# A change to a kernel

A Trainium2 kernel in raw Bass. Each change is traced through the code before it is run; then its result is given, and at the end why.

## The inputs

From the reference program:

~~~python
kernel_name = 'mk_flamingo_gated_d1_seqx_r4_0a0707'
~~~

The reference program's inputs, by name, type and shape:

~~~text
x: float32 [4, 1024, 256]
ctx_768: float32 [4, 154, 192]
mask_BxS2_bk0: bool [4, 154]
g_xattn: float32 [1]
g_ffn: float32 [1]
L0_xattn_W_q: float32 [256, 512]
L0_xattn_W_k: float32 [192, 512]
L0_xattn_W_v: float32 [192, 512]
L0_xattn_W_o: float32 [512, 256]
L0_xattn_b_o: float32 [256]
L0_ffn_gate_w: float32 [32, 256]
L0_ffn_e_bias: float32 [32]
L0_ffn_up_w: float32 [32, 128, 256]
L0_ffn_down_w: float32 [32, 256, 128]
L0_ffn_shared_up_w: float32 [512, 256]
L0_ffn_shared_down_w: float32 [256, 512]
~~~

## The kernel

This version passes the check below. Parts that the changes do not touch are left out, as marked.

~~~python
from contextlib import ExitStack
import concourse.bass as bass
from concourse import mybir
F32 = mybir.dt.float32
BF16 = mybir.dt.bfloat16
I32 = mybir.dt.int32
U32 = mybir.dt.uint32
U8 = mybir.dt.uint8
ALU = mybir.AluOpType
ACT = mybir.ActivationFunctionType
AX_X = mybir.AxisListType.X
P = 128
EPS = 1e-5
BIG = 3.0e38
MASKED = 2.0 ** 100
RSQRT_MAGIC = 1597463007.0
ROUTED_SCALE = 2.5
N_TOK, D = 4096, 256
NB, J = 4, 154
NH, DH, INNER = 8, 64, 512
KC, MC = D // P, INNER // P
NE, NG, GE, TOPG, TOPK = 32, 8, 4, 4, 6
NT = N_TOK // P
TB = 4
NBLK = NT // TB
JP = 160
NCH = NH * JP // P
N_WIN = 8
BANK_H = (3, 2, 3)
BANK_0 = (0, 3, 5)
HALVES = ((0, 4), (1, 5), (2, 6), (3, 7))
REGION = N_TOK + P
N_TILES = 224
N_PAIRS = N_TILES // 2
DUMMY = NE * REGION
WIN = P + J + P
V_SIZE = N_WIN * P
V_AT = NT * D
K_AT = V_AT + NB * V_SIZE
PROB_AT = K_AT + MC * NB * J
Q_AT = PROB_AT + NCH * P
ATT_AT = Q_AT + MC * P
TAIL = NE * 512
RING_BANKS = (0, 1, 2, 3, 4, 5, 7)
FIRST_Q = 11
HEAD_ORDER = ((0, 0), (1, 1), (0, 1), (1, 2), (2, 2), (3, 3), (2, 3), (3, 4), (4, 5), (5, 6), (4, 6), (5, 7), (6, 7),
              (7, 8), (6, 8), (7, 9))
# ... lines 48 to 54 stand in the diff
ROW_0 = DUMMY - TOPK * N_TOK
EARLY, EARLY_PAIRS, XT_EARLY = 8, 8, 6
SEG_END = (EARLY, EARLY, 12, 16, 20, 24, 28, 30, 31, NT)
NSEG = len(SEG_END)
NTAB = -(-NSEG // 4)
C_ALL = C_UP + 4 * NTAB
TABLES = [(4 * a, min(4, NSEG - 4 * a) * NE) for a in range(NTAB)]
DONE = [-(-((TOPK * P * t + NE * (P - 1)) // P) // 2) for t in SEG_END[:-1]]
assert (TOPK * P * EARLY - NE * (P - 1)) // P >= 2 * EARLY_PAIRS
PART_READY = {0: DONE[1], 8: DONE[2], 12: DONE[3], 16: DONE[4], 20: DONE[5], 24: DONE[6]}
PART_LOAD = {DONE[1] + 5 + 12 * t // 5: t for t in range(24)}
PART_LOAD.update({DONE[6] + 5 + 2 * i: 24 + i for i in range(4)})
STORED = sum(p + 13 < N_PAIRS for p in PART_LOAD)
N_EARLY, N_LAST = len(PART_LOAD), NT - SEG_END[6]
ROWS_T, UP, DOWN = 1, 3, 5
LATE = [(i, s) for i in range(FULL, NBLK) for s in range(8) if i >= GAP or s >= 4][:-TB]
SHARED_STEP = {1 + 27 * k // 7: task for k, task in enumerate(LATE)}
def flamingo_block(nc, x, x_t, ctx_t, mask, g_xattn, g_ffn, w_q, w_k, w_v, w_o, b_o, gate_t, e_bias,
                   w_sh, w_moe, consts, out):
    x_tiles = x.rearrange("(t p) d -> p t d", p=P)
    out_tiles = out.rearrange("(t p) d -> t p d", p=P)
    rows = nc.dram_tensor("routed_rows", [DUMMY + NE * P + P, ROW], F32, kind="Internal").ap()
    parts = nc.dram_tensor("token_parts", [TOPK * N_TOK + N_TILES * P, D], F32, kind="Internal").ap()
    part_tiles = parts[0:TOPK * N_TOK, :].rearrange("(t p k) d -> t p (k d)", p=P, k=TOPK)
    with ExitStack() as ctx:
        def sb(name, shape, dt):
            return ctx.enter_context(nc.sbuf_tensor(name, shape, dt))
# ... lines 82 to 84 left out
        x_all = sb("x_all", [P, NT, D], F32)
        big = sb("big", [P, TAIL + 4 * TB * P + TB * ROW + 432], F32)
        xt_in = big[:, 0:V_AT].rearrange("p (t c n) -> p t c n", t=NT, c=KC)
        v_all = [big[:, V_AT + b * V_SIZE:V_AT + (b + 1) * V_SIZE] for b in range(NB)]
# ... lines 89 to 95 left out
        cst = sb("cst", [P, C_ALL], F32)
        ident = cst[:, C_EYE:C_EYE + P]
        iota_e = cst[:, C_IOTA:C_IOTA + NE]
        base_e = cst[:, C_BASE:C_BASE + NE]
        iota_t = cst[:, C_TILE:C_TILE + N_TILES]
        bias_e = sb("bias_e", [P, NE], F32)
        bias_o = sb("bias_o", [P, D], F32)
        gates = sb("gates", [P, 2], F32)
        tanh_g = sb("tanh_g", [P, 2], F32)
        tri_bf = sb("tri_bf", [P, P], BF16)
        ones_bf = sb("ones_bf", [P, P], BF16)
        pad_row = sb("pad_row", [P, ROW], F32)
# ... lines 108 to 110 left out
        nwt = sb("nwt", [P, 3, NT], F32)
        st2 = sb("st2", [P, 6], F32)
        mask_bf = sb("mask_bf", [P, NB, J], BF16)
        mv2 = sb("mv2", [P, 2 * TB, 2], F32)
        rstd2 = sb("rstd2", [P, TB], F32)
        x_n1 = sb("x_n1", [P, 2, D], F32)
        x1t = sb("x1t", [P, KC, P], F32)
        mean_w = x1t[:, 1, :]
        q_t = [big[:, Q_AT:ATT_AT].rearrange("p (m n) -> p m n", m=MC),
               x_n1[:, :, :].rearrange("p a d -> p (a d)").rearrange("p (m n) -> p m n", m=MC)]
        x_n2 = sb("x_n2", [P, 8, ROW], F32)
        mid = sb("mid", [P, 12 * ROW + 2 * 1024], F32)
        ring = mid[:, 0:12 * ROW].rearrange("p (r j d) -> p r j d", r=6, j=2)
        hid = sb("hid", [P, 2, 4, TB * P], F32)
        h_late = hid[:, 1, :, :]
        h_odd = big[:, TAIL:TAIL + 4 * TB * P].rearrange("p (s n) -> p s n", s=4)
        h_shared = [h_late, h_odd] * 3 + [h_late, h_late]
        x_n2b = big[:, TAIL + 4 * TB * P:TAIL + 4 * TB * P + TB * ROW].rearrange("p (t d) -> p t d", t=TB)
        hid_0 = hid[:, 0, :, :].rearrange("p s n -> p (s n)")
        att = sb("att", [P, 3 * NCH * P], F32)
        prob = [att[:, 0:NCH * P], att[:, NCH * P:2 * NCH * P], big[:, PROB_AT:Q_AT]]
# ... lines 132 to 139 stand in the diff
        sums = big[:, 0:N_LAST * TOPK * D].rearrange("p (r k d) -> p r k d", r=N_LAST, k=TOPK)
        parts_sb = [a.rearrange("p (k d) -> p k d", k=TOPK) for a in (
            big[:, TAIL:TAIL + TOPK * D], big[:, TAIL + TOPK * D:TAIL + 2 * TOPK * D],
            x_n2[:, :, :].rearrange("p t d -> p (t d)")[:, 0:TOPK * D])]
        nmax = sb("nmax", [P, 2, NH], F32)
        esum = sb("esum", [P, 2, NH], F32)
        rsum = sb("rsum", [P, 2, NH], F32)
        exp_t = sb("exp_t", [P, P], F32)
        score = sb("score", [P, TB, NE], F32)
        biased = sb("biased", [P, TB, NE], F32)
        mx = sb("mx", [P, TB, 16], F32)
        mn = sb("mn", [P, TB, 16], F32)
        grp = sb("grp", [P, 4, TB, NG], F32)
        best = sb("best", [P, TB, 8], F32)
        group_2 = sb("group_2", [P, TB, 12], F32)
# ... lines 155 to 171 stand in the diff
        run_d = sb("run_d", [P, NE], F32)
        run_h = sb("run_h", [P, NE], F32)
# ... lines 174 to 192 stand in the diff
        skip = sb("skip", [P, NTAB], F32)
        row_i = sb("row_i", [1, N_TILES], I32)
        exp_i = sb("exp_i", [1, N_TILES], I32)
        end_i = sb("end_i", [1, NE], I32)
        flat = hid[:, :, :, :].rearrange("p a s n -> p (a s n)")
        wk, wv, wq, wo = [flat[:, i * 1024:(i + 1) * 1024].rearrange("p (c n) -> p c n", c=n)
                          for i, n in enumerate((2, 2, KC, MC))]
        ctx_w = mid[:, 0:2 * NB * WIN].rearrange("p (c b w) -> p c b w", c=2, b=NB)
        s_x = [sem(f"x_loaded_{i}") for i in range(4)]
        s_xt = [sem(f"x_t_loaded_{i}") for i in range(4)]
        s_wk = sem("key_weights_loaded")
        s_wv = sem("value_weights_loaded")
        s_ctx = [sem(f"context_loaded_{i}") for i in range(2)]
        s_wq = sem("query_weights_loaded")
        s_wo = sem("output_weights_loaded")
        s_wm = sem("query_weights_mean_psum")
        s_wc = sem("query_weights_centred")
        s_const = sem("constants_loaded")
        s_mrow = sem("mask_row_loaded")
        s_sh = sem("shared_weights_loaded")
        s_we = [sem(f"expert_weights_loaded_{i}") for i in range(3)]
# ... lines 214 to 251 left out
        s_sel = sem("selection_ready")
        s_rk = sem("rank_psum")
        s_rkr = sem("rank_taken")
        s_slot = sem("slots_ready")
# ... lines 256 to 270 left out
        s_pick = sem("row_weights_ready")
# ... lines 272 to 279 left out
        def normed_blk(b):
            return norm_sets[b % 3 if b < NBLK - 1 else 3]
        def normed(t):
            return normed_blk(t // TB)[:, t % TB, :]
        def xt(p):
            return xt_early[p % 2] if p < XT_EARLY else xt_late[:, p % 2, :]
        block = ctx.enter_context(nc.Block())
        def map_groups():
            for b in range(0, NB, 2):
# ... lines 289 to 297 left out
        def _(sp):
# ... lines 299 to 312 left out
            sp.dma_start(rows[DUMMY:DUMMY + NE * P, :].rearrange("(t p) d -> p t d", p=P),
                         pad_row[:].unsqueeze(1).broadcast_to([P, NE, ROW])).then_inc(s_zf, 16)
# ... lines 315 to 321 left out
            regs = [[sp.alloc_register(f"sp_row_{i}_{j}") for j in range(4)] for i in range(4)]
            for q in range(NE // 4):
                sp.load(regs[q % 4], end_i[0:1, 4 * q:4 * q + 4])
                for j in range(4):
                    at = sp.snap(regs[q % 4][j], min_val=0, max_val=DUMMY)
                    sp.dma_start(rows[bass.ds(at, P), :], pad_row[:]).then_inc(s_zf, 16)
# ... lines 328 to 331 left out
            def load_rows(p):
                if p % 2 == 0:
                    sp.load(regs[p // 2 % 4], row_i[0:1, 2 * p:2 * p + 4])
                if p >= 6:
                    sp.wait_ge(s_step, ROWS_T + p - 6)
                    sp.wait_ge(s_pick, (p - 6) // 2 + 1)
                for j in range(2):
                    at = sp.snap(regs[p // 2 % 4][p % 2 * 2 + j], min_val=0, max_val=DUMMY + NE * P)
                    sp.dma_start(ring[:, p % 6, j, :], rows[bass.ds(at, P), :]).then_inc(s_ld[p % 6], 16)
# ... lines 341 to 363 left out
        def _(pool):
            for c in range(2):
                nc.gpsimd.memset(ctx_w[:, c, :, 0:P], 0.0)
                nc.gpsimd.memset(ctx_w[:, c, :, P + J:WIN], 0.0)
            for r in range(3):
                nc.gpsimd.memset(prob[r].rearrange("p (h j) -> p h j", h=NH)[:, :, J:JP], 0.0)
            nc.gpsimd.memset(pad_row[:], 0.0)
            for r in range(3):
                nc.gpsimd.memset(norm_sets[r][:, :, R_BASE:ROW], 0.0)
# ... lines 373 to 375 left out
            nc.gpsimd.memset(mean_w, 1.0 / D)
# ... lines 377 to 383 left out
            def normalise(T):
                pool.wait_ge(s_rs, T + 1)
                p3 = prob[T % 3].rearrange("p (h j) -> p h j", h=NH)[:, :, 0:J]
                nc.gpsimd.tensor_tensor(p3, p3, rsum[:, T % 2, :].unsqueeze(2).broadcast_to([P, NH, J]),
                                        ALU.mult).then_inc(s_pn, 1)
# ... lines 389 to 396 left out
            def scatter(i):
                t, k = i // TOPK, i % TOPK
                if t % TB == 0 and k == 0:
                    pool.wait_ge(s_slot, t // TB + 1)
                nc.gpsimd.indirect_dma_start(
                    rows, bass.IndirectOffsetOnAxis(ap=slots[:, t, k:k + 1], axis=0), normed(t), None
# ... lines 403 to 418 left out
            for p in range(N_PAIRS):
                pool.wait_ge(s_ey[p % 2], p // 2 + 1)
                pool.wait_ge(s_step, min(DOWN + p + 1, N_PAIRS + 4))
                for j in range(2):
                    nc.gpsimd.indirect_dma_start(
                        parts, bass.IndirectOffsetOnAxis(ap=place[:, p // 2 % 8, p % 2 * 2 + j:p % 2 * 2 + j + 1], axis=0),
                        y_sb[p % 8][:, j * D:(j + 1) * D], None,
                        bounds_check=bound, oob_is_err=False).then_inc(s_ys[p % 8], 16)
        @block.scalar
        def _(act):
            A = nc.scalar
            for b in range(0, NB, 2):
                for c in range(2):
                    act.dma_start(ctx_w[:, c, b:b + 2, P:P + J],
                                  ctx_t[:, c, b * J:(b + 2) * J].rearrange("p (b j) -> p b j", b=2)).then_inc(s_ctx[b // 2], 16)
            act.dma_start(gates[:, 0:1], g_xattn.partition_broadcast(P)).then_inc(s_const, 16)
            act.dma_start(gates[:, 1:2], g_ffn.partition_broadcast(P)).then_inc(s_const, 16)
            act.dma_start(cst[:], consts).then_inc(s_const, 16)
# ... lines 437 to 439 left out
            act.dma_start(mask_u8, mask.rearrange("b j -> (b j)").partition_broadcast(P)).then_inc(s_mrow, 16)
            act.wait_ge(s_const, 16 * 6)
            A.activation(tanh_g[:], gates[:], ACT.Tanh).then_inc(s_tanh, 1)
# ... lines 443 to 446 left out
            for g, (kind, b, n) in enumerate(groups):
# ... lines 448 to 453 left out
                if g == 8:
                    act.wait_ge(s_wo, 16)
                    A.activation(wo, wo, ACT.Copy, scale=tanh_g[:, 0:1]).then_inc(s_wos, 1)
                if kind == "k":
                    A.activation(k_all[:, n, 2 * b * J:2 * (b + 1) * J], ps[:, bank, 0:2 * J], ACT.Copy,
                                 scale=DH ** -0.5).then_inc(s_ma, 1)
                else:
                    A.activation(v_all[b][:, 512 * n:512 * n + 512], ps[:, bank, :], ACT.Copy).then_inc(s_ma, 1)
            def exps(T, q):
# ... lines 463 to 466 left out
                for i in range(BANK_H[q]):
                    h = BANK_0[q] + i
                    ins = A.activation(prob[T % 3][:, h * JP:h * JP + J], ps[:, q, i * J:(i + 1) * J], ACT.Exp,
                                       bias=nmax[:, T % 2, h:h + 1], scale=rstd1[:, T:T + 1], accum_out=esum[:, T % 2, h:h + 1])
                ins.then_inc(s_exp, 1)
            def normalise(T):
                act.wait_ge(s_rs, T + 1)
                for h in range(NH):
                    p1 = prob[T % 3][:, h * JP:h * JP + J]
                    ins = A.activation(p1, p1, ACT.Copy, scale=rsum[:, T % 2, h:h + 1])
# ... lines 477 to 509 left out
            def logits_exp(b):
# ... lines 511 to 513 left out
                A.activation(exp_t[:], ps[:, 5, 0:P], ACT.Exp, scale=-1.0).then_inc(s_le, 1)
# ... lines 515 to 548 left out
                if p == XT_EARLY:
                    act.wait_ge(s_sca[1], 16 * 24 * 3)
                A.activation(xt(p), ps[:, p % 2, :], ACT.Copy).then_inc(s_xts, 1)
            regs = [[act.alloc_register(f"act_exp_{i}_{j}") for j in range(4)] for i in range(2)]
            def copy_up(p):
                if p == 0:
                    act.wait_ge(s_row, 1)
                    for i in range(3):
                        act.wait_ge(s_we[i], 16)
                if p % 2 == 0:
                    act.load(regs[p // 2 % 2], exp_i[0:1, 2 * p:2 * p + 4])
                for j in range(2):
                    e = act.snap(regs[p // 2 % 2][p % 2 * 2 + j], min_val=0, max_val=NE - 1)
                    ins = A.activation(w_up[p % 2][:, j, :], w_exp[:, bass.ds(e, 1), 0:256].rearrange("p a n -> p (a n)"), ACT.Copy)
                ins.then_inc(s_ewu, 1)
            def save_out(p):
                act.wait_ge(s_step, DOWN + p)
                act.wait_ge(s_pick, p // 2 + 1)
                if p == 6:
                    act.wait_ge(s_sca[1], 16 * 24 * 2)
                if p >= 8:
# ... lines 570 to 576 stand in the diff
                    for i in range(8):
                        act.wait_ge(s_ys[i], 32 * -(-(PART_READY[t] - i) // 8))
                if t == 0:
                    act.wait_ge(s_dn2, 4)
                if t >= 3:
                    act.wait_ge(s_fin, t - 2)
                act.dma_start(parts_sb[t % 3].rearrange("p k d -> p (k d)"), part_tiles[t]).then_inc(s_pl[t % 3], 16)
            for p in range(2):
                save_rows_t(p)
                copy_up(p)
            for p in range(N_PAIRS + 2):
                if p + 2 < N_PAIRS:
                    save_rows_t(p + 2)
                    copy_up(p + 2)
                if p >= 2 and p % 2 == 0:
                    save_out(p - 2)
                if p in SHARED_STEP and SHARED_STEP[p][1] < 4:
                    hidden_late(*SHARED_STEP[p])
                if p in PART_LOAD:
                    load_parts(PART_LOAD[p])
            for t in range(NT - N_LAST, NT):
# ... lines 598 to 600 left out
        def _(dve):
            V = nc.vector
            def newton(var, y, a, half, tmp):
                V.tensor_scalar(a, var, EPS, None, ALU.add)
                V.tensor_scalar(half, var, EPS, -0.5, ALU.add, ALU.mult)
                dve.drain()
                V.tensor_scalar(tmp.bitcast(I32), a.bitcast(I32), 1, None, ALU.logical_shift_right)
                dve.drain()
                V.tensor_scalar(y.bitcast(I32), tmp.bitcast(I32), -1.0, RSQRT_MAGIC, ALU.mult, ALU.add)
                dve.drain()
                for _ in range(3):
                    V.tensor_tensor(a, y, y, ALU.mult)
                    dve.drain()
                    V.tensor_tensor(a, a, half, ALU.mult)
                    dve.drain()
                    V.scalar_tensor_tensor(y, a, 1.5, y, ALU.add, ALU.mult)
                    dve.drain()
# ... lines 618 to 620 left out
            V.tensor_scalar(mask_bf[:].rearrange("p b j -> p (b j)"), mask_u8, -1.0, MASKED / DH, ALU.add, ALU.mult).then_inc(s_mask, 1)
            V.tensor_copy(tri_bf[:], cst[:, C_TRI:C_TRI + P])
            V.tensor_scalar(bias_o[:], bias_o[:], tanh_g[:, 0:1], None, ALU.mult)
            dve.wait_ge(s_clr, 1)
            V.memset(pad_row[:, R_BASE:R_BASE + 1], 1.0).then_inc(s_ready, 1)
# ... lines 626 to 633 left out
            def norm_in_scale(a, b):
                dve.drain()
                n = slice(a, b)
                newton(mv1[:, n, 1], rstd1[:, n], nwt[:, 0, n], nwt[:, 1, n], nwt[:, 2, n])
            for g, (kind, b, n) in enumerate(groups):
# ... lines 639 to 642 left out
                if kind == "k":
                    V.tensor_scalar(k_all[:, n, 2 * b * J:2 * (b + 1) * J], ps[:, bank, 0:2 * J], DH ** -0.5, None,
                                    ALU.mult).then_inc(s_mv, 1)
# ... lines 646 to 659 left out
            def maxima(T, q):
                if q == 0:
                    dve.wait_ge(s_sc, T + 1)
                h, n = BANK_0[q], BANK_H[q]
                V.tensor_reduce(nmax[:, T % 2, h:h + n], ps[:, q, 0:n * J].rearrange("p (a j) -> p a j", a=n),
                                op=ALU.max, axis=AX_X, negate=True)
            def scale_maxima(T, a, b):
                dve.drain()
                V.tensor_scalar(nmax[:, T % 2, a:b], nmax[:, T % 2, a:b], rstd1[:, T:T + 1], None, ALU.mult).then_inc(s_max, 1)
            def invert(T):
                dve.wait_ge(s_exp, 3 * T + 3)
                V.reciprocal(rsum[:, T % 2, :], esum[:, T % 2, :]).then_inc(s_rs, 1)
            def normalise(T):
                p3 = prob[T % 3].rearrange("p (h j) -> p h j", h=NH)[:, :, 0:J]
                V.tensor_tensor(p3, p3, rsum[:, T % 2, :].unsqueeze(2).broadcast_to([P, NH, J]), ALU.mult).then_inc(s_pnv, 1)
            def residual(T):
                dve.wait_ge(s_av, T + 1)
                dve.wait_ge(s_xb, T + 1)
                V.tensor_tensor(x_all[:, T, :], ps[:, 7, 0:D], x_all[:, T, :], ALU.add).then_inc(s_x1, 1)
                dve.drain()
                V.bn_stats(st2[:], x_all[:, T, :])
                dve.drain()
                V.bn_aggr(mv2[:, T % (2 * TB), :], st2[:])
# ... lines 683 to 725 stand in the diff
                for i in range(TB):
                    T = TB * b + i
                    V.tensor_scalar(normed(T)[:, 0:D], x_all[:, T, :], mv[:, i, 0:1], rstd2[:, i:i + 1],
                                    ALU.subtract, ALU.mult).then_inc(s_xn2, 1)
            def add_shared(i, h):
                dve.wait_ge(s_dn, 2 * i + h + 1)
                x2 = x_all[:, TB * i + 2 * h:TB * i + 2 * h + 2, :].rearrange("p t d -> p (t d)")
                V.scalar_tensor_tensor(x2, ps[:, 6 + h, :], tanh_g[:, 1:2], x2, ALU.mult, ALU.add).then_inc(s_acc, 1)
            def add_late(t):
                dve.wait_ge(s_dn2, t - TB * FULL + 1)
                V.scalar_tensor_tensor(x_all[:, t, :], ps[:, 5, t % 2 * D:(t % 2 + 1) * D], tanh_g[:, 1:2], x_all[:, t, :],
                                       ALU.mult, ALU.add).then_inc(s_acc2, 1)
            first, other, low, chosen = [grp[:, i, :, :] for i in range(4)]
            def router_groups(b):
                dve.wait_ge(s_lt, b + 1)
                V.tensor_scalar(score[:].rearrange("p t e -> p (t e)"), ps[:, 5, 0:P], 1.0, None, ALU.add)
                dve.drain()
                V.reciprocal(score[:], score[:])
                dve.drain()
                V.tensor_tensor(biased[:], score[:], bias_e[:].unsqueeze(1).broadcast_to([P, TB, NE]), ALU.add)
                dve.drain()
# ... lines 747 to 757 left out
            def router_select(b):
                for i in range(TB):
                    V.max(best[:, i, :], group_2[:, i, :])
                dve.drain()
                V.memset(best[:, :, TOPG:8], -BIG)
                dve.drain()
                for i in range(TB):
                    V.match_replace(group_r[:, i, :], best[:, i, :], group_2[:, i, :], -2.0e38)
                dve.drain()
                V.tensor_tensor(chosen, group_r[:, :, 0:NG], group_2[:, :, 0:NG], ALU.not_equal)
                dve.drain()
                V.tensor_tensor(masked[:, :, 0:NE].rearrange("p t (g e) -> p t g e", g=NG),
                                biased[:].rearrange("p t (g e) -> p t g e", g=NG),
                                chosen.unsqueeze(3).broadcast_to([P, TB, NG, GE]), ALU.mult)
                dve.drain()
                V.tensor_scalar(masked[:, :, 0:NE], masked[:, :, 0:NE], 0.0, None, ALU.add)
                dve.drain()
                for i in range(TB):
                    V.max(best[:, i, :], masked[:, i, :])
                dve.drain()
                V.memset(best[:, :, TOPK:8], -BIG)
                dve.drain()
                for i in range(TB):
                    V.match_replace(masked_r[:, i, :], best[:, i, :], masked[:, i, :], -2.0e38)
# ... lines 782 to 787 stand in the diff
                V.tensor_reduce(run_d[:], sel[:].rearrange("p t e -> p e t"), op=ALU.add, axis=AX_X)
# ... lines 789 to 801 stand in the diff
                    V.tensor_tensor(run[:, seg * NE:(seg + 1) * NE], live, sel[:, 3, :], ALU.subtract)
                if TB * b + 2 in SEG_END:
                    seg = SEG_END.index(TB * b + 2) + 1
                    V.tensor_tensor(run[:, seg * NE:(seg + 1) * NE], live, run_h[:], ALU.subtract)
                if TB * (b + 1) in SEG_END[:-1]:
                    seg = SEG_END.index(TB * (b + 1)) + 1
# ... lines 808 to 835 stand in the diff
                    scale_maxima(T, 0, BANK_0[1])
                    maxima(T, 1)
                    maxima(T, 2)
                    scale_maxima(T, BANK_0[1], NH)
                if T - 1 in DVE_NORM:
                    dve.drain()
                    normalise(T - 1)
                if T < 6:
                    stats(8 + 4 * T)
                    stats(10 + 4 * T)
                if T == 2:
                    norm_in_scale(8, 20)
                if T == 5:
                    norm_in_scale(20, NT)
                if T >= 3:
                    residual(T - 3)
                if T % 4 == 1 and T >= 9:
                    router_slots((T - 9) // 4)
                if T == NT + 2:
                    V.memset(x_n2c[:, :, R_BASE:ROW], 0.0)
                if T % 4 == 2 and T >= 6:
                    norm_out((T - 6) // 4)
                if T % 4 == 3 and T >= 7:
                    router_groups((T - 7) // 4)
                if T % 4 == 0 and T >= 8:
                    router_select((T - 8) // 4)
                if T < NT:
                    invert(T)
            add_shared(0, 0)
            add_shared(0, 1)
            router_groups(7)
# ... lines 867 to 873 stand in the diff
            V.tensor_tensor(tiles_i, ps[:, 4, 0:4 * NTAB], cst[:, C_UP:C_UP + 4 * NTAB], ALU.add)
            dve.drain()
            V.tensor_scalar(tiles_i, tiles_i, 7, None, ALU.logical_shift_right)
            dve.drain()
            V.tensor_copy(tiles_c.rearrange("p s a n -> p (s a n)"), tiles_i)
            dve.drain()
            V.tensor_tensor(tiles_bf[:], tiles_c[:, 0, :, :], tiles_c[:, 1, :, :], ALU.subtract)
            V.tensor_tensor(tiles_f, tiles_c[:, 0, :, :], tiles_c[:, 1, :, :], ALU.subtract).then_inc(s_til, 1)
            V.tensor_scalar(spill, iota_t, float(P), cst[:, C_PAD:C_PAD + 1], ALU.mult, ALU.add)
            dve.drain()
            V.tensor_scalar(tile_key[:], spill, float(ROW_0 + 1 - TOPK * N_TOK), None, ALU.add)
            dve.wait_ge(s_cum, 1)
            V.tensor_copy(cum[:], ps[:, 4, 64:64 + 2 * NTAB:2])
            dve.drain()
            V.tensor_tensor(excl[:], cum[:], tiles_f[:, :, 0], ALU.subtract)
            V.tensor_tensor(skip[:], tiles_c[:, 0, :, 0], cum[:], ALU.subtract)
            dve.drain()
            for a, (_, n) in enumerate(TABLES):
                V.tensor_scalar(skip_m[0:n, a * P:(a + 1) * P], skip[0:n, a:a + 1].broadcast_to([n, P]), float(P),
                                cst[0:n, C_SEG:C_SEG + 1], ALU.mult, ALU.add)
                V.tensor_scalar(inside[0:n, a, 0:N_TILES], cst[0:n, C_TILE:C_TILE + N_TILES], excl[0:n, a:a + 1], None, ALU.is_ge)
            dve.drain()
            for a, (_, n) in enumerate(TABLES):
                V.scalar_tensor_tensor(inside[0:n, a, 0:N_TILES], cst[0:n, C_TILE:C_TILE + N_TILES], cum[0:n, a:a + 1],
                                       inside[0:n, a, 0:N_TILES], ALU.is_lt, ALU.mult).then_inc(s_pst, 1)
            dve.wait_ge(s_tab, 1)
            V.tensor_tensor(tile_key[:], tile_key[:], ps[:, 5, 0:N_TILES], ALU.add)
            V.tensor_copy(exp_i[:], ps[0:1, 5, 256:256 + N_TILES])
            dve.drain()
# ... lines 903 to 909 stand in the diff
                        dve.wait_ge(s_ys[p % 8], 32 * (p // 8 - 1))
                r = ring[:, 2 * q % 6:2 * q % 6 + 2, :, :].rearrange("p a j d -> p (a j) d")
                V.tensor_tensor(is_e[:], r[:, :, R_ID:R_ID + TOPK], tile_key[:, 4 * q:4 * q + 4].unsqueeze(2).broadcast_to([P, 4, TOPK]),
# ... lines 913 to 924 stand in the diff
                V.tensor_scalar(r, h, 0.0, None, ALU.max)
                dve.drain()
                V.scalar_tensor_tensor(h_t[:, p % 2, :], h, 0.0, r, ALU.max, ALU.mult).then_inc(s_eht, 1)
            def save_out(p):
                dve.wait_ge(s_step, DOWN + p)
                if p == 7:
# ... lines 931 to 937 stand in the diff
            def add_parts(t, step):
                g = parts_sb[t % 3]
                if step == 0:
                    dve.wait_ge(s_pl[t % 3], 16 * (t // 3 + 1))
                    V.tensor_tensor(g[:, 0:3, :], g[:, 0:3, :], g[:, 3:6, :], ALU.add)
                elif step == 1:
                    V.tensor_tensor(g[:, 0, :], g[:, 0, :], g[:, 1, :], ALU.add)
                    V.tensor_tensor(x_all[:, t, :], x_all[:, t, :], g[:, 2, :], ALU.add)
                else:
                    V.tensor_tensor(x_all[:, t, :], x_all[:, t, :], g[:, 0, :], ALU.add).then_inc(s_fin, 1)
            for p in range(N_PAIRS + 2):
                if p < N_PAIRS:
                    relu_square(p)
                if p >= 3 and p % 2:
                    save_out(p - 2)
                if p % 2 == 0 and p < N_PAIRS:
                    pick_rows(p // 2)
                if p in SHARED_STEP and SHARED_STEP[p][1] >= 4:
                    add_late(TB * SHARED_STEP[p][0] + SHARED_STEP[p][1] - 4)
                for step in (2, 1, 0):
# ... lines 958 to 968 left out
            for t in range(NT - N_LAST, NT):
# ... lines 970 to 976 left out
                V.tensor_tensor(x_all[:, t, :], ps[:, t % 4, 0:D], x_all[:, t, :], ALU.add).then_inc(s_fin, 1)
        @block.tensor
        def _(pe):
# ... lines 980 to 992 left out
            for g, (kind, b, n) in enumerate(groups):
# ... lines 994 to 996 left out
                if kind == "k":
                    if n == 0:
                        pe.wait_ge(s_ctx[b], 32)
                    for c in range(2):
                        ins = M(ps[:, bank, 0:2 * J], wk[:, c, n * P:(n + 1) * P], ctx_w[:, c, 2 * b:2 * b + 2, P:P + J],
# ... lines 1002 to 1028 left out
            def mask_row(b, q):
                r = slice(0, DH) if q == 0 else slice(DH, 2 * DH)
                return M(ps[:, q, 0:BANK_H[q] * J].rearrange("p (h j) -> p h j", j=J), ones_bf[r, :],
                         mask_bf[r, b:b + 1, :].broadcast_to([DH, BANK_H[q], J]), start=True, stop=False,
                         skip_group_check=True)
            def head(T, m, half):
                b = T // (NT // NB)
                h = HALVES[m][half]
                q = 0 if h < BANK_0[1] else 1 if h < BANK_0[2] else 2
                r = slice(half * DH, (half + 1) * DH)
                at = (h - BANK_0[q]) * J
                return M(ps[:, q, at:at + J], q_t[T % 2][r, m, :], k_all[r, m, b * J:(b + 1) * J], start=False, stop=True,
                         skip_group_check=True)
            def scores(T):
                b = T // (NT // NB)
# ... lines 1044 to 1077 left out
            def heads_out(T):
                b = T // (NT // NB)
                if T >= 1:
                    pe.wait_ge(s_x1, T)
                for i, (h, c) in enumerate(HEAD_ORDER):
# ... lines 1083 to 1085 left out
                    ins = M(ps[h % 2 * DH:(h % 2 + 1) * DH, 7, h // 2 * P:(h // 2 + 1) * P], v_all[b][:, at:at + DH],
                            prob_t[:, c * P:(c + 1) * P], start=c * P <= h * JP, stop=(c + 1) * P >= h * JP + J,
                            skip_group_check=True)
                ins.then_inc(s_hq, 1)
            def attn_out(T):
# ... lines 1091 to 1093 left out
                for m in range(MC):
                    ins = M(ps[:, 7, 0:D], att_t[:, m * P:(m + 1) * P], wo[:, m, :], start=m == 0, stop=m == MC - 1,
# ... lines 1096 to 1120 left out
            def ranks(b):
                pe.wait_ge(s_sel, b + 1)
                if b >= 1:
                    pe.wait_ge(s_slot, b)
                o = ps[:, 5, 0:P].rearrange("p (t e) -> p t e", t=TB)
                M(o, tri_bf[:], sel[:], start=True, stop=False, skip_group_check=True)
                M(o, ones_bf[:], live.unsqueeze(1).broadcast_to([P, TB, NE]), start=False, stop=False, skip_group_check=True)
                for i in range(TB - 1):
                    ins = M(o[:, i + 1:TB, :], ones_bf[:], sel[:, i:i + 1, :].broadcast_to([P, TB - 1 - i, NE]),
# ... lines 1130 to 1144 left out
            def down(i, h):
# ... lines 1146 to 1151 left out
                for t in (2 * h, 2 * h + 1):
                    for s in range(4):
                        ins = M(ps[:, 6 + h, t % 2 * D:(t % 2 + 1) * D], h_shared[i][:, s, t * P:(t + 1) * P], down_sh[:, s, :],
# ... lines 1155 to 1163 left out
            def down_late(t):
# ... lines 1165 to 1169 left out
                for s in range(4):
                    ins = M(ps[:, 5, t % 2 * D:(t % 2 + 1) * D], h[:, s, t % TB * P:(t % TB + 1) * P], down_sh[:, s, :],
# ... lines 1172 to 1219 left out
            pe.wait_ge(s_slot, NBLK)
            for a, (s, n) in enumerate(TABLES):
                for i in range(2):
                    at = 2 * (i * NTAB + a)
# ... lines 1224 to 1228 left out
            for a, (_, n) in enumerate(TABLES):
# ... lines 1230 to 1232 left out
                ins = M(ps[0:n, 4, at:at + 2], cst[0:n, C_CUM:C_CUM + n], tiles_f[0:n, a, :], start=a == 0, stop=True,
# ... lines 1234 to 1237 left out
            for a, (_, n) in enumerate(TABLES):
                pe.wait_ge(s_pst, a + 1)
                M(ps[:, 5, 0:N_TILES], skip_m[0:n, a * P:(a + 1) * P], inside[0:n, a, 0:N_TILES], start=a == 0,
                  stop=a == NTAB - 1, skip_group_check=True)
            for a, (_, n) in enumerate(TABLES):
                ins = M(ps[0:2, 5, 256:256 + N_TILES], cst[0:n, C_EXP:C_EXP + 2], inside[0:n, a, 0:N_TILES], start=a == 0,
                        stop=a == NTAB - 1, skip_group_check=True)
# ... lines 1245 to 1252 left out
            regs = [[pe.alloc_register(f"pe_exp_{i}_{j}") for j in range(4)] for i in range(2)]
# ... lines 1254 to 1262 left out
            def expert(p, j):
                return pe.snap(regs[p // 2 % 2][p % 2 * 2 + j], min_val=0, max_val=NE - 1)
            def expert_up(p):
                pe.wait_ge(s_xts, p + 1)
                pe.wait_ge(s_ewu, p + 1)
                for j in range(2):
                    for c in range(KC):
                        ins = M(ps[:, 2 + p % 2, j * P:(j + 1) * P], w_up[p % 2][:, j, c * P:(c + 1) * P],
# ... lines 1271 to 1273 left out
            def expert_down(p):
                if p % 2 == 0:
                    pe.load(regs[p // 2 % 2], exp_i[0:1, 2 * p:2 * p + 4])
# ... lines 1277 to 1281 left out
                for j in range(2):
                    e = expert(p, j)
                    ins = M(ps[:, 6 + p % 2, j * D:(j + 1) * D], h_t[:, p % 2, j * P:(j + 1) * P],
                            w_exp[:, bass.ds(e, 1), 256:512].rearrange("p a n -> p (a n)"),
# ... lines 1286 to 1305 left out
            for t in range(N_LAST):
                pe.wait_ge(s_pl2[t], 16)
                for k in range(2, TOPK):
                    ins = M(ps[:, t, 0:D], ident, sums[:, t, k, :], start=k == 2, stop=k == TOPK - 1)
# ... lines 1310 to 1312 left out
def kernel(x, ctx_768, mask_BxS2_bk0, g_xattn, g_ffn, L0_xattn_W_q, L0_xattn_W_k, L0_xattn_W_v, L0_xattn_W_o,
# ... lines 1314 to 1333 left out
    sdn = np.asarray(L0_ffn_shared_down_w).reshape(D, 4, P).transpose(2, 1, 0).reshape(P, -1)
# ... lines 1335 to 1346 left out
    consts[NE:2 * NE, C_UP + 2 * NTAB:C_UP + 2 * NTAB + 2] = 0
    consts[:, C_DST:C_UP] = (np.arange(P)[:, None, None] * TOPK + np.arange(TB)[:, None] * P * TOPK + np.arange(TOPK)).reshape(P, -1)
    arrays = {
        "x": x.reshape(-1, D),
        "x_t": x.reshape(NT, P, KC, P).transpose(3, 0, 2, 1),
        "ctx_t": by_rows(np.asarray(ctx_768).transpose(2, 0, 1).reshape(-1, NB * J), 2),
# ... lines 1353 to 1358 left out
        "w_sh": np.concatenate([sup, sdn], axis=1),
        "w_moe": np.concatenate([ups, downs], axis=2),
# ... lines 1361 to 1372 left out
~~~

## The check

Each version is built for the chip and then run in the instruction-level simulator with its race detector on. The run must end, and the outputs must be finite and agree with the reference within bounds. A version can fail by a data race, a semaphore race, a deadlock, NaN or inf, wrong values, a read of memory that it has not written, or a refusal by the build. The simulator fills memory that was never written with NaN and refuses most reads of bytes that still belong to an earlier tile. The race detector takes semaphore waits and drains, with what follows from them, as order. Queue order serves between TensorE's matmuls and transposes, except in the row-tile case below; on another engine it does not order a compute instruction's write after an earlier compute instruction's read, whatever the distance. It also counts as data races, when nothing orders them, two engines on one PSUM bank and 32-partition quadrant, reads included; two matmuls from different row tiles of one tiling mode into one bank and quadrant; and two Pool instructions in which different Q7 cores both read or both write the same 16 partitions, the cores being counted from each operand's start partition. A wait on an engine's compute instruction covers its earlier compute instructions. Most reads of SBUF or PSUM bytes last written under another tensor's name are refused, padding included.

## Change 1, to the kernel above

~~~diff
--- before.py
+++ after.py
@@ -48,7 +48,7 @@
 C_EYE, C_IOTA, C_BASE, C_TRI, C_CUM, C_TILE, C_EXP, C_SEG, C_PAD, C_DST = 0, 128, 160, 192, 320, 448, 672, 673, 674, 675
 C_UP = C_DST + TB * TOPK
 PAUSE = 320
-R_ID, R_W, R_TO, R_BASE, ROW = D, D + TOPK, D + 2 * TOPK, D + 3 * TOPK, D + 3 * TOPK + 2
+R_ID, R_W, R_TO, R_BASE, ROW = D, D + TOPK, D + TOPK + NE, D + 2 * TOPK + NE, D + 2 * TOPK + NE + 2
 GAP, FULL = 5, 3
 DVE_NORM = tuple(t for t in range(10, NT) if t % 4 in (2, 3))
 ACT_NORM = tuple(t for t in range(10, NT) if t % 4 in (0, 1))
@@ -132,8 +132,8 @@
         x_n2c = att[:, 0:TB * ROW].rearrange("p (t d) -> p t d", t=TB)
         prob_t = att[:, 2 * NCH * P:3 * NCH * P]
         xt_late = att[:, 0:1024].rearrange("p (r n) -> p r n", r=2)
-        h_t = att[:, 1616:2128].rearrange("p (r n) -> p r n", r=2)
-        w_up = [att[:, i:i + 512].rearrange("p (j n) -> p j n", j=2) for i in (1104, 2128)]
+        h_t = att[:, 1720:2232].rearrange("p (r n) -> p r n", r=2)
+        w_up = [att[:, i:i + 512].rearrange("p (j n) -> p j n", j=2) for i in (1208, 2232)]
         x2t = [a.rearrange("p (c n) -> p c n", c=KC) for a in (
             hid_0[:, 0:1024], hid_0[:, 1024:2048], mid[:, 0:1024], mid[:, 1024:2048], mid[:, 2048:3072],
             mid[:, 12 * ROW:12 * ROW + 1024], mid[:, 12 * ROW + 1024:12 * ROW + 2048], att[:, 2816:3840])]
@@ -155,17 +155,16 @@
         group_r = sb("group_r", [P, TB, 12], F32)
         masked = sb("masked", [P, TB, NE + 2], F32)
         masked_r = sb("masked_r", [P, TB, NE + 2], F32)
-        hot = sb("hot", [P, TB, TOPK, NE], F32)
-        picked = sb("picked", [P, TB, TOPK, NE], F32)
-        relu = [hot[:, :, :, :].rearrange("p t k e -> p (t k e)")[:, 0:256], x_n1[:, 0, :]]
-        xt_early = [picked[:, :, :, :].rearrange("p t k e -> p (t k e)")[:, 0:512],
-                    hot[:, :, :, :].rearrange("p t k e -> p (t k e)")[:, 256:768]]
+        scratch = [sb(f"scratch_{i}", [P, n], F32) for i, n in enumerate((768, 512))]
+        relu = [scratch[0][:, 0:256], x_n1[:, 0, :]]
+        xt_early = [scratch[1][:, 0:512],
+                    scratch[0][:, 256:768]]
         y_sb = [hid_0[:, i * 512:(i + 1) * 512] for i in range(4)] + [
-            hot[:, :, :, :].rearrange("p t k e -> p (t k e)")[:, 256:768],
-            picked[:, :, :, :].rearrange("p t k e -> p (t k e)")[:, 0:512],
+            scratch[0][:, 256:768],
+            scratch[1][:, 0:512],
             x_n2[:, :, :].rearrange("p t d -> p (t d)")[:, TOPK * D:TOPK * D + 512],
             big[:, TAIL + 2 * TOPK * D:TAIL + 2 * TOPK * D + 512]]
-        mask_u8 = picked[:, :, :, :].rearrange("p t k e -> p (t k e)")[:, 0:NB * J // 4].bitcast(U8)
+        mask_u8 = scratch[1][:, 0:NB * J // 4].bitcast(U8)
         sel = sb("sel", [P, TB, NE], BF16)
         run = sb("run", [P, (NSEG + 1) * NE], BF16)
         live = run[:, NSEG * NE:(NSEG + 1) * NE]
@@ -174,19 +173,19 @@
         total = sb("total", [P, TB], F32)
         key = sb("key", [P, TB, NE], F32)
         slots = sb("slots", [P, NT, TOPK], U32)
-        weight = sb("weight", [P, TB, TOPK], F32)
         tile_key = sb("tile_key", [P, N_TILES], F32)
         to_spill = sb("to_spill", [P, 4], F32)
         is_e = sb("is_e", [P, 4, TOPK], F32)
-        pick = sb("pick", [P, 4, 2, TOPK], F32)
-        pair_w = sb("pair_w", [P, 8, 4, 2], F32)
+        pick = sb("pick", [P, 4, TOPK], F32)
+        picked_to = sb("picked_to", [P, 4], F32)
+        pair_w = sb("pair_w", [P, 8, 4], F32)
         place = sb("place", [P, 8, 4], U32)
         tiles_i = x_n1[:, 0, 0:4 * NTAB].bitcast(I32)
         tiles_f = x_n1[:, 0, 16:16 + 2 * NTAB].rearrange("p (a n) -> p a n", a=NTAB)
         spill = x_n1[:, 1, 0:N_TILES]
         tiles_c = x1t[:, 0, 0:4 * NTAB].rearrange("p (s a n) -> p s a n", s=2, a=NTAB)
         inside = att[:, 1536:1536 + NTAB * 256].rearrange("p (a n) -> p a n", a=NTAB)
-        skip_m = sb("skip_m", [P, NTAB * P], F32)
+        skip_m = scratch[0][:, 0:NTAB * P]
         tiles_bf = sb("tiles_bf", [P, NTAB, 2], BF16)
         cum = sb("cum", [P, NTAB], F32)
         excl = sb("excl", [P, NTAB], F32)
@@ -570,7 +569,7 @@
                     act.wait_ge(s_ys[p % 8], 32 * (p // 8))
                 for j in range(2):
                     ins = A.activation(y_sb[p % 8][:, j * D:(j + 1) * D], ps[:, 6, j * D:(j + 1) * D], ACT.Copy,
-                                       scale=pair_w[:, p // 2 % 8, j, 0:1])
+                                       scale=pair_w[:, p // 2 % 8, j:j + 1])
                 ins.then_inc(s_ey[0], 1)
             def load_parts(t):
                 if t in PART_READY:
@@ -683,43 +682,8 @@
             def norm_out(b):
                 mv, y = mv2[:, b % 2 * TB:(b % 2 + 1) * TB, :], rstd2[:]
                 a, half, tmp = [nwt[:, i, 0:TB] for i in range(3)]
-                r, w = normed_blk(max(b - 1, 0)), weight[:]
-                dve.drain()
-                V.tensor_scalar(a, mv[:, :, 1], EPS, None, ALU.add)
-                V.tensor_scalar(half, mv[:, :, 1], EPS, -0.5, ALU.add, ALU.mult)
-                if b >= 1:
-                    V.tensor_reduce(w, picked[:], op=ALU.add, axis=AX_X)
-                    V.tensor_scalar(r[:, :, R_TO:R_TO + TOPK], cst[:, C_DST:C_DST + TB * TOPK].rearrange("p (t k) -> p t k", t=TB),
-                                    float(TB * (b - 1) * P * TOPK), None, ALU.add)
-                dve.drain()
-                V.tensor_scalar(tmp.bitcast(I32), a.bitcast(I32), 1, None, ALU.logical_shift_right)
-                if b >= 1:
-                    V.tensor_reduce(total[:], w, op=ALU.add, axis=AX_X)
-                dve.drain()
-                V.tensor_scalar(y.bitcast(I32), tmp.bitcast(I32), -1.0, RSQRT_MAGIC, ALU.mult, ALU.add)
-                if b >= 1:
-                    V.tensor_scalar(total[:], total[:], 1e-20, None, ALU.add)
-                dve.drain()
-                V.tensor_tensor(a, y, y, ALU.mult)
-                if b >= 1:
-                    V.reciprocal(total[:], total[:])
-                dve.drain()
-                V.tensor_tensor(a, a, half, ALU.mult)
-                if b >= 1:
-                    V.tensor_scalar(total[:], total[:], tanh_g[:, 1:2], ROUTED_SCALE, ALU.mult, ALU.mult)
-                dve.drain()
-                V.scalar_tensor_tensor(y, a, 1.5, y, ALU.add, ALU.mult)
-                if b >= 1:
-                    V.tensor_tensor(r[:, :, R_W:R_W + TOPK], w, total[:].unsqueeze(2).broadcast_to([P, TB, TOPK]),
-                                    ALU.mult).then_inc(s_slot, 1)
-                dve.drain()
-                for _ in range(2):
-                    V.tensor_tensor(a, y, y, ALU.mult)
-                    dve.drain()
-                    V.tensor_tensor(a, a, half, ALU.mult)
-                    dve.drain()
-                    V.scalar_tensor_tensor(y, a, 1.5, y, ALU.add, ALU.mult)
-                    dve.drain()
+                dve.drain()
+                newton(mv[:, :, 1], y, a, half, tmp)
                 if 3 <= b < NBLK - 1:
                     dve.wait_ge(s_x2p, b - 2)
                     dve.wait_ge(s_sca[b % 3], 16 * 24 * (b // 3))
@@ -782,6 +746,14 @@
                 dve.drain()
                 V.tensor_tensor(sel[:], masked_r[:, :, 0:NE], masked[:, :, 0:NE], ALU.not_equal).then_inc(s_sel, 1)
             def router_slots(b):
+                r = normed_blk(b)
+                w = r[:, :, R_W:R_W + NE]
+                dve.drain()
+                V.tensor_tensor(w, score[:], sel[:], ALU.mult)
+                V.tensor_scalar(r[:, :, R_TO:R_TO + TOPK], cst[:, C_DST:C_DST + TB * TOPK].rearrange("p (t k) -> p t k", t=TB),
+                                float(TB * b * P * TOPK), None, ALU.add)
+                dve.drain()
+                V.tensor_reduce(total[:], w, op=ALU.add, axis=AX_X)
                 dve.wait_ge(s_rk, b + 1)
                 V.tensor_tensor(key[:], ps[:, 5, 0:P].rearrange("p (t e) -> p t e", t=TB),
                                 base_e.unsqueeze(1).broadcast_to([P, TB, NE]), ALU.add).then_inc(s_rkr, 1)
@@ -789,13 +761,16 @@
                 if TB * b + 2 in SEG_END:
                     V.tensor_tensor(run_h[:], sel[:, 2, :], sel[:, 3, :], ALU.add)
                 dve.drain()
+                V.tensor_scalar(total[:], total[:], 1e-20, None, ALU.add)
                 V.tensor_tensor(key[:], key[:], sel[:], ALU.mult)
                 V.tensor_tensor(live, live, run_d[:], ALU.add)
                 dve.drain()
+                V.reciprocal(total[:], total[:])
                 for i in range(TB):
                     V.max(best[:, i, :], key[:, i, :])
                 dve.drain()
-                V.tensor_copy(normed_blk(b)[:, :, R_ID:R_ID + TOPK], best[:, :, 0:TOPK])
+                V.tensor_scalar(total[:], total[:], tanh_g[:, 1:2], ROUTED_SCALE, ALU.mult, ALU.mult)
+                V.tensor_copy(r[:, :, R_ID:R_ID + TOPK], best[:, :, 0:TOPK])
                 V.tensor_scalar(slots[:, TB * b:TB * b + TB, :], best[:, :, 0:TOPK], -1.0, None, ALU.add)
                 if TB * b + 3 in SEG_END:
                     seg = SEG_END.index(TB * b + 3) + 1
@@ -808,28 +783,8 @@
                     V.tensor_copy(run[:, seg * NE:(seg + 1) * NE], live)
                     if TB * (b + 1) == EARLY:
                         V.tensor_copy(run[:, (seg + 1) * NE:(seg + 2) * NE], live)
-                V.tensor_tensor(hot[:], key[:].unsqueeze(2).broadcast_to([P, TB, TOPK, NE]),
-                                best[:, :, 0:TOPK].unsqueeze(3).broadcast_to([P, TB, TOPK, NE]), ALU.is_equal)
-                dve.drain()
-                V.tensor_tensor(picked[:], hot[:], score[:].unsqueeze(2).broadcast_to([P, TB, TOPK, NE]), ALU.mult)
-                dve.drain()
-            def router_weights(b):
-                r = normed_blk(b)
-                w = weight[:]
-                V.tensor_reduce(w, picked[:], op=ALU.add, axis=AX_X)
-                V.tensor_scalar(r[:, :, R_TO:R_TO + TOPK], cst[:, C_DST:C_DST + TB * TOPK].rearrange("p (t k) -> p t k", t=TB),
-                                float(TB * b * P * TOPK), None, ALU.add)
-                dve.drain()
-                V.tensor_reduce(total[:], w, op=ALU.add, axis=AX_X)
-                dve.drain()
-                V.tensor_scalar(total[:], total[:], 1e-20, None, ALU.add)
-                dve.drain()
-                V.reciprocal(total[:], total[:])
-                dve.drain()
-                V.tensor_scalar(total[:], total[:], tanh_g[:, 1:2], ROUTED_SCALE, ALU.mult, ALU.mult)
-                dve.drain()
-                V.tensor_tensor(r[:, :, R_W:R_W + TOPK], w, total[:].unsqueeze(2).broadcast_to([P, TB, TOPK]),
-                                ALU.mult).then_inc(s_slot, 1)
+                dve.drain()
+                V.tensor_tensor(w, w, total[:].unsqueeze(2).broadcast_to([P, TB, NE]), ALU.mult).then_inc(s_slot, 1)
             for T in range(NT + 3):
                 if T < NT:
                     maxima(T, 0)
@@ -867,7 +822,6 @@
             router_select(7)
             add_shared(1, 0)
             router_slots(7)
-            router_weights(7)
             add_shared(1, 1)
             dve.wait_ge(s_cnt, 1)
             V.scalar_tensor_tensor(end_i[:], ps[0:1, 4, 32:32 + NE], -1.0, base_e[0:1, :], ALU.add, ALU.add).then_inc(s_end, 1)
@@ -903,7 +857,9 @@
             V.tensor_scalar(row_i[:], tile_key[0:1, :], -1.0, None, ALU.add).then_inc(s_row, 1)
             add_shared(2, 0)
             add_shared(2, 1)
+            regs = [[dve.alloc_register(f"dve_exp_{i}_{j}") for j in range(4)] for i in range(2)]
             def pick_rows(q):
+                dve.load(regs[q % 2], exp_i[0:1, 4 * q:4 * q + 4])
                 for p in (2 * q, 2 * q + 1):
                     dve.wait_ge(s_ld[p % 6], 32 * (p // 6 + 1))
                     if q >= 8:
@@ -913,12 +869,14 @@
                                 ALU.is_equal)
                 V.tensor_tensor(to_spill[:], r[:, :, R_BASE], spill[:, 4 * q:4 * q + 4], ALU.mult)
                 dve.drain()
-                V.tensor_tensor(pick[:], r[:, :, R_W:R_W + 2 * TOPK].rearrange("p a (c k) -> p a c k", c=2),
-                                is_e[:].unsqueeze(2).broadcast_to([P, 4, 2, TOPK]), ALU.mult)
-                dve.drain()
-                V.tensor_reduce(pair_w[:, q % 8, :, :], pick[:], op=ALU.add, axis=AX_X)
-                dve.drain()
-                V.tensor_tensor(place[:, q % 8, :], pair_w[:, q % 8, :, 1], to_spill[:], ALU.add).then_inc(s_pick, 1)
+                V.tensor_tensor(pick[:], r[:, :, R_TO:R_TO + TOPK], is_e[:], ALU.mult)
+                for j in range(4):
+                    e = dve.snap(regs[q % 2][j], min_val=0, max_val=NE - 1)
+                    V.tensor_copy(pair_w[:, q % 8, j:j + 1], r[:, j, R_W:R_W + NE][:, bass.ds(e, 1)])
+                dve.drain()
+                V.tensor_reduce(picked_to[:], pick[:], op=ALU.add, axis=AX_X)
+                dve.drain()
+                V.tensor_tensor(place[:, q % 8, :], picked_to[:], to_spill[:], ALU.add).then_inc(s_pick, 1)
             def relu_square(p):
                 dve.wait_ge(s_step, UP + p)
                 h, r = ps[:, 2 + p % 2, 0:256], relu[p % 2]
@@ -931,7 +889,7 @@
                     dve.wait_ge(s_sca[2], 16 * 24 * 2)
                 if p >= 8:
                     dve.wait_ge(s_ys[p % 8], 32 * (p // 8))
-                w = pair_w[:, p // 2 % 8, 2:4, 0]
+                w = pair_w[:, p // 2 % 8, 2:4]
                 V.tensor_tensor(y_sb[p % 8].rearrange("p (j d) -> p j d", j=2),
                                 ps[:, 7, :].rearrange("p (j d) -> p j d", j=2),
                                 w.unsqueeze(2).broadcast_to([P, 2, D]), ALU.mult).then_inc(s_ey[1], 1)
~~~

### Trace

1. The hunks, in order.
- Row layout: R_W 262 keeps its start but holds 32 floats; R_TO 268→294, R_BASE 274→300, ROW 276→302. Sizes of `big`, `x_n2`, `mid`, `pad_row`, `rows` follow.
- `att` offsets: `w_up` 1208 and 2232, `h_t` 1720.
- `hot` and `picked` become `scratch[0]` (768) and `scratch[1]` (512); `relu`, `xt_early`, `y_sb`, `mask_u8` are re-pointed.
- `weight` goes; `pick` and `pair_w` shrink; `picked_to` is new; `skip_m` becomes `scratch[0][:, 0:384]`.
- ACT `save_out`: scale from `pair_w[:, p // 2 % 8, j:j + 1]`.
- `norm_out` loses the delayed weight work and calls `newton`.
- `router_slots` computes weights in the row and increments `s_slot`; `router_weights` goes.
- `pick_rows`: registers from `exp_i`, a dynamic column copy into `pair_w`, and `picked_to` for `place`. DVE `save_out` reads `pair_w[..., 2:4]`.

2. Layout. A row is 256 + 6 + 32 + 6 + 2 = 302, without gap or overlap. `x_n2c` is `att[0:1208]`, `w_up[0]` 1208–1720, `h_t` 1720–2232, `w_up[1]` 2232–2744, and the last `x2t` begins at 2816, so none collide. `inside` is 1536–2304 (NTAB = 3) and lies over `w_up` and `h_t`. `copy_up(0)` waits `s_row`, which DVE raises after `s_tab`, when the table matmuls have read `inside`. `h_t` is written after `s_step`, later still on PE. That closes.

3. Does the longer `x_n2b` clash in `big`? It is 18432 to 19640; `big` ends at 16384 + 2048 + 1208 + 432 = 20072. `y_sb[7]` is 19456–19968 and overlaps it. `save_out(7)` has `dve.wait_ge(s_sca[2], 16 * 24 * 2)`, the scatters of blocks 2 and 5. `y_sb[6]` is `x_n2` 1536–2048, inside the second four rows (1208–2416), guarded by `s_sca[1]` at `p == 6`. The definition of `norm_sets` is left out; the waits match this assignment.

4. Is `x_n2c` safe at its new end? 1104–1208 still lies in `prob[0]` (0–1280), last used by T = 30. DVE's `residual(30)` at T = 33 waits `s_av` 31 before the memset at T = 34. Closed by that wait.

5. Space, in floats: +104 (`big`) +208 (`x_n2`) +312 (`mid`) +26 (`pad_row`) −256 (`hot`/`picked`) −384 (`skip_m`) −24 −24 −32 +4 = −66. The kernel shrinks by 264 bytes a partition.

6. Scratch aliasing. `skip_m` covers `scratch[0]` 0–384, so it lies under `relu[0]` (0–256) and `xt_early[1]` / `y_sb[4]` (256–768). DVE writes `skip_m` after `cum`; PE reads it for `ps[:, 5, 0:N_TILES]`. `relu_square(0)` writes `relu[0]` after `dve.wait_ge(s_step, UP + p)`, a PE signal from the pair loop. DVE also passes `dve.wait_ge(s_tab, 1)` beforehand, which covers the earlier matmuls. ACT's `xt(1)` copies a PE result of pair 1, and `copy_up(0)` has already waited `s_row` behind `s_tab`. `skip_m` rows 0 to n are both written and read, so no NaN enters. `mask_u8` uses 154 floats of `scratch[1]`; DVE consumes it at the start, and the next writer is `xt_early[0]`.

7. `router_slots` in order: drain; `w = score*sel` and R_TO; drain; `total` reduce; wait `s_rk`; `key`, `run_d`; drain; `total` + 1e-20, `key*sel`, `live`; drain; reciprocal, `max`; drain; scale of `total`, R_ID, `slots`, `run` copies; drain; `w*total`. Each step of `total` stands one drain after the previous one. The Trainium skill warns that a DVE read after write is unsafe on queue order alone; every such pair here has a drain. `sel` from `router_select` and `w` are each drained before use.

8. Is the row free when written? `norm_out(b)` at T = 4b + 6 waits `s_sca[b % 3]` at 384·(b // 3) for b from 3 to 6; `router_slots(b)` runs at T = 4b + 9. For b = 3 the count is 384, all 24 scatters of block 0. For b = 7 the row is `x_n2c`, unused before. At b = 0 nothing was scattered. So writing the weights in place needs no further wait.

9. `s_slot`. Old increments came in `norm_out(b + 1)` and `router_weights(7)`: eight. New ones are one per `router_slots(0..7)`: eight, one step earlier. `scatter` waits t // TB + 1, PE `ranks(b)` waits b, and the tables wait NBLK = 8. The increment is on the last instruction, behind a drain, covering R_ID, R_TO, `slots`, `live` and `run`. Earlier signalling cannot starve a wait. `live` is written only after `s_rk`, so `ranks(b)` has finished reading it.

10. `norm_out`: `newton(mv[:, :, 1], y, a, half, tmp)` has the same arithmetic, three iterations, and a trailing drain before `normed(T)` is written. `nwt` was last used by `norm_in_scale(20, NT)` at T = 5, also drained. The call after `router_slots` begins with a drain. Between the last `w*total` and `score`'s next write at T = 4b + 11 lie those drains.

11. `dve.load(regs[q % 2], exp_i[0:1, 4 * q:4 * q + 4])`: `exp_i` is written by DVE's `tensor_copy`, followed by a drain, then `row_i` and `add_shared`. The read is therefore ordered. At q = 55 it reads 220–223, inside 224. Each of the two register sets is reloaded before its snaps, as ACT does on its own engine. The operand `r[:, j, 262:294][:, ds(e,1)]` is [P, 1], matching `pair_w[:, q % 8, j:j + 1]`; both are fp32 SBUF, with a dynamic free offset.

12. Is column e the right weight for every row of a tile? `expert(p, j)` and `copy_up` index `w_exp` with the same `exp_i`, so a tile is one expert's. A token's row in that region has e selected, and its column e is score·2.5·tanh/sum, which the old `is_e` selection gave. Pad rows come from `pad_row`, zero except R_BASE = 1: weight 0, `picked_to` 0, spill place. Dummy tiles start at or after DUMMY, rows of the same pad. Unselected columns are zero through `sel`. The sum now runs over 32 columns with 26 zeros, a rounding matter.

13. `pick_rows` ordering. `pair_w` slot q % 8 is rewritten after the `s_ys` waits when q ≥ 8: at q = 8, p = 16 and 17 wait 32·1, the stores of pairs 0 and 1, which followed the reads. The copies read `ring` before the `s_pick` increment on `place`, and SP reuses the ring only after `s_pick`. `picked_to` is reduced after a drain and used after another; the previous `place` read is followed by drains of the next trip before the reduce. `pick` is likewise rewritten behind drains.

14. Consumers: even p reads j = 0, 1 and odd p reads 2:4, as [P, 2] broadcast to [P, 2, 256]. ACT waits `s_pick` at p // 2 + 1; DVE reads behind its own drains. Tile 4q + j maps to slot j for both.

15. Weighing: no fault was found. The riskiest new access is the register-indexed copy from `ring`, closed by the `exp_i` drain before it and by `.then_inc(s_pick, 1)` on `place` after it; next is `skip_m` in `scratch[0]`, closed by `dve.wait_ge(s_tab, 1)`. What remains is in left-out lines, such as another use of a removed name. The forecast is a pass.

Verdict before the run: it passes the check (chance of passing: 89 in 100).

### Result

The version passed the check.

## Why change 1 passed

A near version failed with a data race:

~~~text
RaceCondition: Single-core race (core 0)
READ(sel) without proper synchronization with prior op WRITE(sel) which is DVE instruction #951, but this READ is only synchronized with DVE instructions through #950.
Prior Instruction I-9038 : DVE TensorTensor out=[dt.bfloat16@sel_set:[[128, 128], [1, 128]]] in=[dt.float32@masked_r_set:[[136, 128], [34, 4], [1, 32]], dt.float32@masked_set:[[136, 128], [34, 4], [1, 32]]] op=AluOpType.not_equal  update:S[selection_ready]++1
Current Instruction I-9041 : DVE TensorTensor out=[dt.float32@att_set+262:[[3840, 128], [302, 4], [1, 32]]] in=[dt.float32@score_set:[[128, 128], [1, 128]], dt.bfloat16@sel_set:[[128, 128], [1, 128]]] op=AluOpType.mult 
~~~

From that version to this one:

~~~diff
--- before.py
+++ after.py
@@ -749,4 +749,5 @@
                 r = normed_blk(b)
                 w = r[:, :, R_W:R_W + NE]
+                dve.drain()
                 V.tensor_tensor(w, score[:], sel[:], ALU.mult)
                 V.tensor_scalar(r[:, :, R_TO:R_TO + TOPK], cst[:, C_DST:C_DST + TB * TOPK].rearrange("p (t k) -> p t k", t=TB),
~~~

The weakest place is the first instruction of `router_slots`: `V.tensor_tensor(w, score[:], sel[:], ALU.mult)`. Before change 1, the first reads of `sel` there followed `dve.wait_ge(s_rk, b + 1)`, and PE's `ranks(b)` had itself waited `s_sel`. That chain ordered DVE's own write. The new product stands ahead of that wait, so for block 7 the added `dve.drain()` alone must do it.

The near version lacks just that line. Its message pairs I-9038, the `not_equal` write of `sel` in `router_select`, with I-9041, the product. The output `att_set+262` is `R_W` of `x_n2c`, so this is `router_slots(7)`. Between the two calls stands only `add_shared(1, 0)`, which has a wait on `s_dn` but no drain; the message says the read is synchronised only through #950, one before the write.

For blocks 0 to 6, `residual` runs between selection and slots, and it drains, so those pairs were likely covered anyway.

The deciding rule: a DVE read after a DVE write needs a drain or wait. The message applies it, and the Trainium skill states that the pipeline's own flush does not make such a read safe.

The trace in hindsight. The forecast was right. Step 7 decided it: it lists the opening drain before `w = score*sel` and says `sel` is drained before use. It did not single out `router_slots(7)` or note that the read had moved ahead of the `s_rk` wait; step 15 ranked the ring copy as riskier. The sums recount: 302 floats a row, 1208 for `x_n2c`, a net −66 floats. Steps 3 and 8 rested on the left-out `norm_sets`, step 6 on PE lines left out, step 12 on the left-out row tables. The pass settles those doubts for the simulator's check, not for a chip.

To carry over. When a change moves a DVE read of DVE-written data ahead of a cross-engine wait that used to order it, check for a drain between write and read at every call, above all the peeled last call, where the loop's drains no longer stand between.
